# A change to a kernel

A Trainium2 kernel in raw Bass. Each change is traced through the code before it is run; then its result is given, and at the end why.

## The inputs

From the reference program:

~~~python
kernel_name = 'mk_perceiver_d1_seqx_r2_420c5b'
~~~

The reference program's inputs, by name, type and shape:

~~~text
x: float32 [8, 64, 512]
ctx_1024: float32 [8, 1601, 512]
L0_xattn_Wq: float32 [512, 512]
L0_xattn_Wk: float32 [512, 512]
L0_xattn_Wv: float32 [512, 512]
L0_xattn_gru_wih: float32 [1536, 512]
L0_xattn_gru_whh: float32 [1536, 512]
L0_xattn_gru_bih: float32 [1536]
L0_xattn_gru_bhh: float32 [1536]
L0_xattn_slot_norm_w: float32 [512]
L0_xattn_input_norm_w: float32 [512]
L0_attn_Wqkv: float32 [1536, 512]
L0_attn_bqkv: float32 [1536]
L0_attn_Wo: float32 [512, 512]
L0_attn_bo: float32 [512]
L0_ffn_router_w: float32 [512, 8]
L0_ffn_router_b: float32 [8]
L0_ffn_routed_w1: float32 [8, 512, 256]
L0_ffn_routed_w3: float32 [8, 512, 256]
L0_ffn_routed_w2: float32 [8, 256, 512]
L0_ffn_shared_w1: float32 [2, 512, 256]
L0_ffn_shared_w3: float32 [2, 512, 256]
L0_ffn_shared_w2: float32 [2, 256, 512]
~~~

## The kernel

This version passes the check below. Parts that the changes do not touch are left out, as marked.

~~~python
from contextlib import ExitStack
import concourse.bass as bass
from concourse import mybir
F32 = mybir.dt.float32
F16 = mybir.dt.float16
I32 = mybir.dt.int32
ALU = mybir.AluOpType
ACT = mybir.ActivationFunctionType
AX = mybir.AxisListType.X
P = 128
B, K, D, M = 8, 64, 512, 1601
DC = D // P
# ... lines 13 to 20 left out
ROWS = B * K
RT = ROWS // P
# ... lines 23 to 34 left out
NE, NS = 8, 2
# ... lines 36 to 38 left out
class Steps:
    def __init__(self, eng, sem):
        self.eng, self.sem, self.base, self.n = eng, sem, 0, 0
# ... lines 42 to 45 left out
    def after(self, n):
        self.eng.wait_ge(self.sem, self.base + n)
def rsqrt(dve, st, v, y, t):
    st.after(st(dve.tensor_scalar(y.bitcast(I32), v.bitcast(I32), -0.5, MAGIC, ALU.mult, ALU.add)))
    for _ in range(3):
        st.after(st(dve.tensor_tensor(t, y, y, ALU.mult)))
        st.after(st(dve.scalar_tensor_tensor(t, t, -0.5, v, ALU.mult, ALU.mult)))
        st.after(st(dve.scalar_tensor_tensor(y, t, 1.5, y, ALU.add, ALU.mult)))
# ... lines 54 to 61 left out
def normalise(dve, st, src, dst, mv, small, ready):
    var, rstd, tmp = (small[:, j] for j in range(3))
    st.after(st(dve.tensor_scalar(var, mv[:, :, 1], LN_EPS, None, ALU.add)))
    rsqrt(dve, st, var, rstd, tmp)
    for t in range(RT):
        dve.tensor_scalar(dst[:, t], src[:, t], mv[:, t, 0:1], rstd[:, t:t + 1], ALU.subtract,
                          ALU.mult).then_inc(ready, 1)
# ... lines 69 to 87 left out
def prepare_weights(nc, w, c, dram, slots, xr, big):
    sems = []
    with ExitStack() as ctx:
        def sb(name, shape, dt=F32):
            return ctx.enter_context(nc.sbuf_tensor(name, shape, dt))
        def sem(name):
            sems.append(nc.alloc_semaphore(name=name))
            return sems[-1]
        bank = ctx.enter_context(nc.psum_tensor("w_bank", [P, 8, 512], F32))
# ... lines 97 to 168 left out
        def _(pool):
# ... lines 170 to 175 left out
            pool.affine_select(out=c.ident32[:], in_=c.ident32[:], compare_op=ALU.not_equal, fill=1.0,
                               base=0, pattern=[[-1, P]], channel_multiplier=1).then_inc(consts_done, 1)
# ... lines 178 to 180 left out
        def _(act):
# ... lines 182 to 189 left out
            def folded_row(f):
                act.wait_ge(folded_f32, f + 1)
                act.copy(fold_dst(f, 0), f32row[:, f % 2]).then_inc(folded_hi, 1)
            for kind, k in order:
                if kind == "fold":
                    folded_row(k)
                    if k == TURN_X:
                        for t in range(RT):
                            act.wait_ge(xT_done, t + 1)
                            act.copy(slots[:, t].rearrange("p c r -> p (c r)"), bank[:, 2 + t % 2, :]).then_inc(h0_ready, 1)
# ... lines 200 to 211 left out
        def _(dve):
            st = Steps(dve, dve_done)
            def split_raw(j):
# ... lines 215 to 217 left out
                dve.scalar_tensor_tensor(lo, src, WS, hi, ALU.mult, ALU.subtract).then_inc(qkv_split, 1)
            def turned_block(t):
                dve.wait_ge(turned_hi, t + 1)
                dve.scalar_tensor_tensor(turn_dst(t, 1), turned_view(t), WS, turn_dst(t, 0), ALU.mult,
                                         ALU.subtract).then_inc(turned_lo, 1)
            def folded_row(f):
# ... lines 224 to 226 left out
                if f < DC:
                    dve.scalar_tensor_tensor(f32row[:, f % 2], bank[:, f % 2, :], w_slot[:, f:f + 1], w_in_row,
                                             ALU.mult, ALU.mult).then_inc(folded_f32, 1)
                else:
                    dc = (f - DC) % DC
                    dve.tensor_scalar(f32row[:, f % 2], bank[:, f % 2, :], w_in[:, dc:dc + 1], None,
                                      ALU.mult).then_inc(folded_f32, 1)
            def folded_low(f):
                dve.wait_ge(folded_hi, f + 1)
                dve.tensor_tensor(fold_dst(f, 1), f32row[:, f % 2], fold_dst(f, 0), ALU.subtract).then_inc(folded_lo, 1)
# ... lines 237 to 242 left out
            st(dve.tensor_scalar(vecs[:, 0:2 * DC], vecs[:, 0:2 * DC], 1.0 / WS, None, ALU.mult))
            st(dve.tensor_tensor(c.b_rz[:], bih[:, 0:8], bhh[:, 0:8], ALU.add))
# ... lines 245 to 308 left out
def slot_attention(nc, w, c, dram, slots, rows, big, e):
    with ExitStack() as ctx:
        def sb(name, shape, dt=F32):
            return ctx.enter_context(nc.sbuf_tensor(name, shape, dt))
        def sem(name):
            return ctx.enter_context(nc.semaphore(name))
# ... lines 315 to 376 left out
        def _(sp):
# ... lines 378 to 386 left out
            for n in range(NS):
# ... lines 388 to 390 left out
        def _(act):
            def slots_out(n, src):
                act.copy(hs[n][:, 0], src).then_inc(h_hi[n], 1)
                act.activation(hn_xn[n][:, 0:DC * K].rearrange("p (c k) -> p c k", c=DC), src,
                               ACT.Square).then_inc(h_sq[n], 1)
            def first_slots(pair, n):
                slots_out(n, whole(pair, n))
                act.copy(h[n][:], whole(pair, n)).then_inc(h_first[n], 1)
# ... lines 399 to 402 left out
            def tile_out(pair, n, t):
                act.wait_ge(tile_turned[n], pair * MT + t + 1)
                act.copy(ctxT[n][:, t].rearrange("p s c m -> p (s c m)").bitcast(F32),
                         score[n][:, t % 2 * 512:t % 2 * 512 + 512]).then_inc(turned_out[n], 1)
            def exponentials(n, step):
                act.wait_ge(shifted[n], step)
                act.activation(e32[n], e32[n], ACT.Exp, scale=SLOT_SCALE).then_inc(expd[n], 1)
            def attn_high(n, step):
                act.wait_ge(attn_f32[n], step)
                act.copy(attn[n][:, 0], e32[n]).then_inc(attn_hi[n], 1)
# ... lines 413 to 471 left out
        def _(dve):
            st = Steps(dve, dve_done)
            def slots_low(n, event, src):
                dve.wait_ge(h_hi[n], event)
                dve.tensor_tensor(hs[n][:, 1], src, hs[n][:, 0], ALU.subtract).then_inc(h_lo[n], 1)
            def norms(pair, n, a, b):
                dve.wait_ge(squares[n], pair * MT + b)
                st.after(st(dve.tensor_scalar(ssq[n][:, a:b], ssq[n][:, a:b], 1.0 / D, RMS_EPS, ALU.mult, ALU.add)))
                rsqrt(dve, st, ssq[n][:, a:b], rrow[n][:, a:b], rtmp[n][:, a:b])
            def low_tiles(pair, a, b):
                for t in range(a, b):
                    dve.wait_ge(tile_high, pair * MT + t + 1)
                    dve.scalar_tensor_tensor(ctxn[1][:, t, 1], raw(1, t), rrow[1][:, t:t + 1], ctxn[1][:, t, 0],
                                             ALU.mult, ALU.subtract).then_inc(tile_split[1], 1)
            def split_tiles(n, a, b):
                high = {}
                for t in range(a, b + 1):
                    if t < b:
                        high[t] = st(dve.tensor_scalar(ctxn[n][:, t, 0], raw(n, t), rrow[n][:, t:t + 1], None, ALU.mult))
                    if t > a:
                        st.after(high[t - 1])
                        dve.scalar_tensor_tensor(ctxn[n][:, t - 1, 1], raw(n, t - 1), rrow[n][:, t - 1:t],
                                                 ctxn[n][:, t - 1, 0], ALU.mult, ALU.subtract).then_inc(tile_split[n], 1)
            def q_out(n, step):
                v, y, t = (small[n][:, j] for j in range(3))
                dve.wait_ge(q_done[n], step)
                st.after(st(dve.tensor_scalar(v, score[n][:, 768:832], WS * WS / D, RMS_EPS * WS * WS, ALU.mult, ALU.add)))
                rsqrt(dve, st, v, y, t)
                st.after(st(dve.tensor_tensor(f32t[n][:], score[n][:, 512:768].rearrange("p (c k) -> p c k", c=DC),
                                              y.unsqueeze(1).to_broadcast([P, DC, K]), ALU.mult)))
                st.after(st(dve.tensor_copy(qs[n][:, 0], f32t[n][:])))
                dve.tensor_tensor(qs[n][:, 1], f32t[n][:], qs[n][:, 0], ALU.subtract).then_inc(q_split[n], 1)
            def softmax_shift(n, step):
                s = score[n][:, 0:MT * K].rearrange("p (t k) -> p t k", k=K)
                dve.wait_ge(scored[n], step)
                st.after(st(dve.tensor_reduce(rowmax[n][:], s, AX, ALU.max)))
                dve.tensor_tensor(e32[n], s, rowmax[n][:].unsqueeze(2).to_broadcast([P, MT, K]),
                                  ALU.subtract).then_inc(shifted[n], 1)
            def softmax_norm(n, step):
                dve.wait_ge(expd[n], step)
                st.after(st(dve.tensor_reduce(rowsum[n][:], e32[n], AX, ALU.add)))
                st.after(st(dve.reciprocal(rowsum[n][:], rowsum[n][:])))
                dve.scalar_tensor_tensor(e32[n], e32[n], AS, rowsum[n][:].unsqueeze(2).to_broadcast([P, MT, K]),
                                         ALU.mult, ALU.mult).then_inc(attn_f32[n], 1)
            def softmax_low(n, step):
                dve.wait_ge(attn_hi[n], step)
                dve.tensor_tensor(attn[n][:, 1], e32[n], attn[n][:, 0], ALU.subtract).then_inc(attn_lo[n], 1)
            def attn_sums(n, step):
                s = attn_sum[n]
                st.after(st(dve.tensor_reduce(s[:], e32[n][:, 0:MT - 1].rearrange("p t k -> p k t"), AX, ALU.add)))
                dve.tensor_tensor(s[0:TAIL], s[0:TAIL], e32[n][0:TAIL, MT - 1], ALU.add).then_inc(attn_summed[n], 1)
            def update_out(n, step):
                r = small[n][:, 0]
                dve.wait_ge(updated[n], step)
                st.after(st(dve.tensor_scalar(r, score[n][:, 256:320], RMS_EPS * AS, None, ALU.add)))
                st.after(st(dve.reciprocal(r, r)))
                st.after(st(dve.tensor_tensor(f32t[n][:], score[n][:, 0:256].rearrange("p (c k) -> p c k", c=DC),
                                              r.unsqueeze(1).to_broadcast([P, DC, K]), ALU.mult)))
                st.after(st(dve.tensor_copy(us[n][:, 0], f32t[n][:])))
                dve.tensor_tensor(us[n][:, 1], f32t[n][:], us[n][:, 0], ALU.subtract).then_inc(u_split[n], 1)
            def gates_in(n, step):
                dve.wait_ge(gated[n], step)
                for part, dst, bias in ((0, rz[n], c.b_rz), (1, hn_xn[n], c.b_n)):
                    ins = dve.scalar_tensor_tensor(dst.rearrange("p (c k) -> p c k", k=K),
                                                   gate[n][:, part, :].rearrange("p (c k) -> p c k", k=K), 1.0 / WS,
                                                   bias[:].unsqueeze(2).to_broadcast([P, 2 * DC, K]), ALU.mult, ALU.add)
                ins.then_inc(gates_f32[n], 1)
            def candidate(n, step):
                f = f32t[n][:].rearrange("p c k -> p (c k)")
                dve.wait_ge(rz_tanh[n], step)
                st.after(st(dve.scalar_tensor_tensor(f, rz[n][:, 0:256], 1.0, hn_xn[n][:, 0:256], ALU.add, ALU.mult)))
                dve.scalar_tensor_tensor(f, f, 0.5, hn_xn[n][:, 256:512], ALU.mult, ALU.add).then_inc(cand_sum[n], 1)
            def new_slots(n, step, dst):
                diff, z = (rz[n][:, a:a + 256].rearrange("p (c k) -> p c k", c=DC) for a in (0, 256))
                dve.wait_ge(cand_tanh[n], step)
                st.after(st(dve.tensor_tensor(diff, h[n][:], cand[n][:], ALU.subtract)))
                st.after(st(dve.scalar_tensor_tensor(diff, z, 1.0, diff, ALU.add, ALU.mult)))
                dve.scalar_tensor_tensor(dst, diff, 0.5, cand[n][:], ALU.mult, ALU.add).then_inc(h_new[n], 1)
            def pair_rounds(pair, has_next):
                st.base, st.n = MT + 2 * 11 + pair * PAIR_OWN, 0
# ... lines 552 to 622 left out
        def _(pe):
# ... lines 624 to 668 left out
            def update(step, n):
# ... lines 670 to 672 left out
                first = True
                for dc in range(DC):
                    for t in range(MT):
                        for a, b in split_passes(lambda i: ctxn[n][0:rows[t], t, i, dc * P:(dc + 1) * P],
                                                 lambda i: attn[n][0:rows[t], i, t]):
                            mm = pe.matmul(score[n][:, dc * K:(dc + 1) * K], a, b, start=first, stop=True,
                                           skip_group_check=True)
                            first = False
# ... lines 681 to 719 left out
def project_qkv(nc, c, dram, slots, rows, folded, wT, woT, big):
    with ExitStack() as ctx:
        def sb(name, shape, dt=F32):
            return ctx.enter_context(nc.sbuf_tensor(name, shape, dt))
        def sem(name):
            return ctx.enter_context(nc.semaphore("p_" + name))
        bank = ctx.enter_context(nc.psum_tensor("p_bank", [P, 8, 512], F32))
        xn = slots[:].rearrange("p t c r -> p t (c r)")
        xT = sb("p_xT", [P, 2, DC, ROWS], F16)
# ... lines 729 to 735 left out
        wo_in, b_in, h_rows, x_rows, xn_ready, x_turned, x_hi, x_lo, turned, turned_hi, turned_lo, \
            b_turned, b_out, projected, proj_out, moved, dve_done = (sem(n) for n in (
                "wo_in", "b_in", "h_rows", "x_rows", "xn_ready", "x_turned", "x_hi", "x_lo", "turned",
# ... lines 739 to 755 left out
        def _(act):
# ... lines 757 to 765 left out
            for t in range(RT):
                act.wait_ge(x_turned, t + 1)
                act.copy(xT[:, 0, :, t * P:(t + 1) * P], bank[:, t, :].rearrange("p (c r) -> p c r", c=DC)).then_inc(x_hi, 1)
# ... lines 769 to 775 left out
        def _(dve):
            st = Steps(dve, dve_done)
            dve.wait_ge(big.x_in, 16)
            for t in range(RT):
                dve.wait_ge(h_rows, t + 1)
                dve.tensor_tensor(rows[:, t], bank[:, t, :], rows[:, t], ALU.add).then_inc(x_rows, 1)
            dve.wait_ge(x_rows, RT)
            layernorm(dve, st, rows, xn, stats, mv, small, xn_ready)
            def turned_low(j):
                dve.wait_ge(turned_hi, j + 1)
                dve.scalar_tensor_tensor(turned_dst(j, 1), bank[:, 4 + j % 4, :].rearrange("p (c g) -> p c g", c=DC),
                                         WS, turned_dst(j, 0), ALU.mult, ALU.subtract).then_inc(turned_lo, 1)
            for j in range(AHEAD):
                turned_low(j)
            for t in range(RT):
                dve.wait_ge(x_hi, t + 1)
                dve.tensor_tensor(xT[:, 1, :, t * P:(t + 1) * P], bank[:, t, :].rearrange("p (c r) -> p c r", c=DC),
                                  xT[:, 0, :, t * P:(t + 1) * P], ALU.subtract).then_inc(x_lo, 1)
# ... lines 794 to 798 left out
        def _(pe):
# ... lines 800 to 820 left out
            pe.wait_ge(x_lo, RT)
# ... lines 822 to 824 left out
            for j in range(NJ):
# ... lines 826 to 830 left out
                for dc in range(DC):
                    for a, b in split_passes(lambda i: wT[:, i, dc, j * P:(j + 1) * P], lambda i: xT[:, i, dc, :]):
# ... lines 833 to 835 left out
def head_attention(nc, c, dram, slots, rows, folded, woT, big, ex):
    qT, kT, vT = folded
    with ExitStack() as ctx:
        def sb(name, shape, dt=F32):
            return ctx.enter_context(nc.sbuf_tensor(name, shape, dt))
        def sem(name):
            return ctx.enter_context(nc.semaphore("t_" + name))
# ... lines 843 to 845 left out
        yb = ctx.enter_context(nc.psum_tensor("t_y", [P, 512], F32))
# ... lines 847 to 880 left out
        def _(act):
            def side_by_side(src, k):
                return src[:, :, 64 * k:64 * k + 64].rearrange("e c (m r) -> e m c r", r=4)
            def q_block(k):
                if k >= 2:
                    act.wait_ge(scored, k - 1)
                act.copy(q_heads[:, k % 2].rearrange("e m (c r) -> e m c r", r=4), side_by_side(qT, k)).then_inc(q_ready, 1)
            def v_block(k):
                if k >= 2:
                    act.wait_ge(v_turned, k - 1)
                act.copy(v_heads[:, k % 2].rearrange("e g (h c r) -> e (g h) c r", h=2, r=4),
                         side_by_side(vT, k)).then_inc(v_ready, 1)
            def v_in(k):
# ... lines 894 to 896 left out
                act.copy(v[:, k % 2].rearrange("p g e -> p (g e)"), vb[:, 0:GB * HD]).then_inc(v_out, 1)
            def probs_turned(k):
                for j in range(2):
# ... lines 900 to 902 left out
                    act.copy(pT[:, k % 2, 4 * j:4 * j + 4, :].rearrange("p g q -> p (g q)"), probT[:, j, :]).then_inc(pT_out, 1)
            def vals_high(t):
                act.wait_ge(moved[t], 64)
                act.copy(valsS[:, 0, :, t * P:(t + 1) * P], valsT[:, :, t * P:(t + 1) * P]).then_inc(vals_hi, 1)
            def exponentials(k):
                act.wait_ge(shifted, k + 1)
                ek = e[:, k % 2].rearrange("p g k -> p (g k)")
                act.activation(ek, ek, ACT.Exp, scale=HEAD_SCALE).then_inc(expd, 1)
# ... lines 911 to 929 left out
        def _(dve):
            st = Steps(dve, dve_done)
            def add_bo():
                dve.wait_ge(bo_in, 16)
                for t in range(RT):
                    dve.tensor_tensor(rows[:, t], rows[:, t], bo_row[:], ALU.add).then_inc(bo_added, 1)
            def shift(k):
                s = score[:, k % 2, :].rearrange("p (g k) -> p g k", k=64)
                dve.wait_ge(scored, k + 1)
                st.after(st(dve.tensor_reduce(stat[:, k % 2, 0], s, AX, ALU.max)))
                dve.tensor_tensor(e[:, k % 2], s, stat[:, k % 2, 0].unsqueeze(2).to_broadcast([P, GB, 64]),
                                  ALU.subtract).then_inc(shifted, 1)
            def norm(k):
                dve.wait_ge(expd, k + 1)
                total = stat[:, k % 2, 1]
                st.after(st(dve.tensor_reduce(total, e[:, k % 2], AX, ALU.add)))
                st.after(st(dve.reciprocal(total, total)))
# ... lines 947 to 950 left out
                for g in range(2):
                    half = slice(64 * g, 64 * g + 64)
                    ins = dve.tensor_tensor(prob[half, k % 2, :, half], e[half, k % 2],
                                            total[half].unsqueeze(2).to_broadcast([64, GB, 64]), ALU.mult)
# ... lines 955 to 961 left out
            def vals_low(t):
                dve.wait_ge(vals_hi, t + 1)
                dve.tensor_tensor(valsS[:, 1, :, t * P:(t + 1) * P], valsT[:, :, t * P:(t + 1) * P],
                                  valsS[:, 0, :, t * P:(t + 1) * P], ALU.subtract).then_inc(vals_lo, 1)
            def add_y(t):
                dve.wait_ge(y_done, t + 1)
                dve.wait_ge(bo_added, RT)
                dve.scalar_tensor_tensor(rows[:, t], yb[:], 1.0 / WS, rows[:, t], ALU.mult, ALU.add).then_inc(y_out, 1)
# ... lines 970 to 990 left out
        def _(pe):
# ... lines 992 to 1026 left out
            def project(t):
# ... lines 1028 to 1031 left out
                for dc in range(DC):
                    for a, b in split_passes(lambda i: valsS[:, i, dc, t * P:(t + 1) * P], lambda i: woT[:, i, dc, :]):
                        mm = pe.matmul(yb[:], a, b, start=(n == 0), stop=(n == 3 * DC - 1))
# ... lines 1035 to 1054 left out
    eng.dma_start(e.raw[:, slot, 2].rearrange("p (c n) -> p c n", c=src.shape[1]), src).then_inc(e.w2_in[slot], 16)
def experts(nc, c, dram, rows, out, e):
    with ExitStack() as ctx:
        def sb(name, shape, dt=F32):
            return ctx.enter_context(nc.sbuf_tensor(name, shape, dt))
        def sem(name):
            return ctx.enter_context(nc.semaphore("e_" + name))
        yb = ctx.enter_context(nc.psum_tensor("e_y", [P, RT, D], F32))
        hid = ctx.enter_context(nc.psum_tensor("e_hid", [P, 2, HH, ROWS], F32))
        xn = sb("e_xn", [P, RT, D])
        xT = sb("e_xT", [P, DC, ROWS])
        xs = sb("e_xs", [P, 2, DC, ROWS], F16)
        small = sb("e_small", [P, 3, RT])
        rw = sb("e_rw", [P, DC, NE])
        rb_row = sb("e_rb_row", [P, NE])
        rank = sb("e_rank", [P, NE])
        lg = sb("e_lg", [P, RT, NE])
        key = sb("e_key", [P, RT, NE])
        pick1 = sb("e_pick1", [P, RT, NE])
        pick2 = sb("e_pick2", [P, RT, NE])
        rest = sb("e_rest", [P, RT, NE])
        col = sb("e_col", [P, 4, RT])
        gT = sb("e_gT", [NE, 2, ROWS], F16)
        sel = sb("e_sel", [NE, NE, P], F16)
        gate_row = sb("e_gate_row", [P, NE, ROWS])
        raw = e.raw
        ws = sb("e_ws", [P, 2, 2, 3, 1024], F16)
        th = sb("e_th", [P, HH * ROWS])
        gs = sb("e_gs", [P, 2, 2, HH, ROWS], F16)
        x_ready, x_turned, x_out, x_hi, x_lo, r_in, routed, router_out, gexp_in, gexp_out, gates_out, g_turned, gT_hi, gT_lo, \
            spread, spread_out, w13_hi, w13_lo, w2_hi, w2_lo, hid_done, tanhd, hid_read, g_f32, g_hi, g_lo, y_done, y_last, y_out, o_out, \
            consts, dve_done = (sem(n) for n in (
                "x_ready", "x_turned", "x_out", "x_hi", "x_lo", "r_in", "routed", "router_out", "gexp_in", "gexp_out",
                "gates_out", "g_turned", "gT_hi", "gT_lo", "spread", "spread_out", "w13_hi", "w13_lo", "w2_hi", "w2_lo", "hid_done", "tanhd",
                "hid_read", "g_f32", "g_hi", "g_lo", "y_done", "y_last", "y_out", "o_out", "consts", "dve_done"))
        def experts_in_turn(eng, base, body):
            for n in range(NS):
                body(n, 0, n % 2, n, False)
            with eng.Fori(0, NE // 2 - 1) as i:
                base(i)
                for u in range(2):
                    body(NS + 2 * i + u, i + 1, u, 2 * i + u, True)
            base(NE // 2 - 1)
            for u in range(2):
                body(NS + NE - 2 + u, NE // 2, u, NE - 2 + u, True)
        def left(n, ahead):
            return not isinstance(n, int) or n + ahead < NS + NE
        block = ctx.enter_context(nc.Block())
        @block.sync
        def _(sp):
            sp.dma_start(rw[:], dram.router_w.rearrange("(c p) n -> p c n", p=P)).then_inc(r_in, 16)
            sp.dma_start(rb_row[:], dram.router_b.partition_broadcast(P)).then_inc(r_in, 16)
            with sp.Fori(0, NE // 2) as i:
                for u in range(2):
                    n = NS + 2 * i + u
                    sp.wait_ge(w13_lo, n - 1)
                    load_w13(sp, dram.routed, 2 * i + u, e, u)
                    sp.wait_ge(w2_lo, n - 1)
                    load_w2(sp, dram.routed, 2 * i + u, e, u)
            for t in range(RT):
                sp.wait_ge(y_out, t + 1)
                sp.dma_start(out.rearrange("b k d -> (b k) d")[t * P:(t + 1) * P, :], rows[:, t]).then_inc(o_out, 16)
            sp.wait_ge(o_out, 16 * RT)
        @block.gpsimd
        def _(pool):
            for n in range(NE):
                pool.memset(rank[:, n:n + 1], float(NE - n)).then_inc(consts, 1)
        @block.scalar
        def _(act):
            def high_w13(n, turn, slot):
                act.wait_ge(e.w13_in[slot], (turn + 1) * 32)
                if not isinstance(n, int) or n >= 2:
                    act.wait_ge(hid_done, n - 1)
                act.activation(ws[:, slot, 0, 0:2], raw[:, slot, 0:2], ACT.Copy, scale=WS).then_inc(w13_hi, 1)
            def high_w2(n, turn, slot):
                act.wait_ge(e.w2_in[slot], (turn + 1) * 16)
                if not isinstance(n, int) or n >= 2:
                    act.wait_ge(y_done, n - 1)
                act.activation(ws[:, slot, 0, 2], raw[:, slot, 2], ACT.Copy, scale=WS).then_inc(w2_hi, 1)
            high_w13(0, 0, 0)
# ... lines 1135 to 1146 stand in the diff
                               scale=0.5 / (WS * WS)).then_inc(spread_out, 1)
            def expert(n, turn, slot, ex, is_routed):
                act.wait_ge(hid_done, n + 1)
# ... lines 1150 to 1156 stand in the diff
                        gates_spread(m)
                act.wait_ge(g_f32, n + 1)
# ... lines 1159 to 1164 stand in the diff
        @block.vector
        def _(dve):
            st = Steps(dve, dve_done)
            normalise(dve, st, rows, xn, e.mv, small, x_ready)
            def low_w13(n, slot):
                dve.wait_ge(w13_hi, n + 1)
                dve.scalar_tensor_tensor(ws[:, slot, 1, 0:2], raw[:, slot, 0:2], WS, ws[:, slot, 0, 0:2], ALU.mult,
                                         ALU.subtract).then_inc(w13_lo, 1)
            def low_w2(n, slot):
                dve.wait_ge(w2_hi, n + 1)
# ... lines 1175 to 1215 stand in the diff
                    dve.tensor_tensor(th[:], th[:], h3, ALU.mult).then_inc(hid_read, 1)
                    dve.wait_ge(hid_read, n + 1)
                    gr = gate_row[:, bass.ds(ex, 1)].rearrange("p a t -> p (a t)").unsqueeze(1).to_broadcast([P, HH, ROWS])
                    dve.tensor_tensor(th[:].rearrange("p (c t) -> p c t", c=HH), th[:].rearrange("p (c t) -> p c t", c=HH),
                                      gr, ALU.mult).then_inc(g_f32, 1)
                else:
                    dve.scalar_tensor_tensor(th[:], th[:], 0.5 * GS / (WS * WS), h3, ALU.mult, ALU.mult).then_inc(hid_read, 1)
                    dve.wait_ge(hid_read, n + 1)
                    dve.nop().then_inc(g_f32, 1)
                if left(n, 1):
                    low_w2(n + 1, 1 - slot)
# ... lines 1227 to 1236 stand in the diff
                dve.scalar_tensor_tensor(rows[:, t], yb[:, t, :], 1.0 / (WS * GS), rows[:, t], ALU.mult,
                                         ALU.add).then_inc(y_out, 1)
        @block.tensor
        def _(pe):
            for t in range(RT):
                pe.wait_ge(x_ready, t + 1)
# ... lines 1243 to 1255 stand in the diff
                if not (isinstance(n, int) and n == 0):
                    pe.wait_ge(hid_read, n)
                for j in range(2):
                    for hc in range(HH):
                        k = 0
                        for dc in range(DC):
                            at = dc * HH * P + hc * P
                            for a, b in split_passes(lambda i: ws[:, slot, i, j, at:at + P], lambda i: xs[:, i, dc, :]):
                                mm = pe.matmul(hid[:, j, hc, :], a, b, start=(k == 0), stop=(k == 3 * DC - 1))
                                k += 1
                mm.then_inc(hid_done, 1)
            def down(n, slot, first, last):
                pe.wait_ge(w2_hi, n + 1)
                pe.wait_ge(w2_lo, n + 1)
                pe.wait_ge(g_hi, n + 1)
                pe.wait_ge(g_lo, n + 1)
                for t in range(RT):
                    k = 0
                    for hc in range(HH):
                        for a, b in split_passes(lambda i: gs[:, slot, i, hc, t * P:(t + 1) * P],
                                                 lambda i: ws[:, slot, i, 2, hc * D:(hc + 1) * D]):
                            mm = pe.matmul(yb[:, t, :], a, b, start=(first and k == 0), stop=(last and k == 5),
                                           skip_group_check=True)
                            k += 1
                    if last:
# ... lines 1281 to 1289 stand in the diff
            mm.then_inc(g_turned, 1)
            pe.wait_ge(gT_lo, 1)
            def spread_gates(n):
                if n >= RT:
                    pe.wait_ge(spread_out, n - RT + 1)
                for i in range(2):
                    mm = pe.matmul(yb[:, (n + 2) % RT, :], sel[:, n, :], gT[:, i], start=(i == 0), stop=(i == 1))
# ... lines 1297 to 1303 stand in the diff
                for u in range(2):
                    n = NS + 2 * i + u
                    hidden(n, u)
                    down(n - 1, (u + 1) % 2, False, False)
            down(NS + NE - 1, 1, False, True)
class Named:
    pass
def perceiver_kernel(nc, x, ctx_1024, Wq, Wk, Wv, gru_wih, gru_whh, gru_bih, gru_bhh, slot_norm_w, input_norm_w,
                     Wqkv, bqkv, Wo, bo, router_w, router_b, routed_w1, routed_w3, routed_w2,
                     shared_w1, shared_w3, shared_w2, out):
    dram = Named()
    dram.x, dram.ctx, dram.Wq, dram.Wk, dram.Wv = x, ctx_1024, Wq, Wk, Wv
    dram.gru_wih, dram.gru_whh, dram.gru_bih, dram.gru_bhh = gru_wih, gru_whh, gru_bih, gru_bhh
    dram.slot_norm_w, dram.input_norm_w = slot_norm_w, input_norm_w
    dram.Wqkv, dram.bqkv, dram.Wo, dram.bo = Wqkv, bqkv, Wo, bo
    dram.router_w, dram.router_b = router_w, router_b
    dram.routed, dram.shared = (routed_w1, routed_w3, routed_w2), (shared_w1, shared_w3, shared_w2)
    with ExitStack() as ctx:
        def sb(name, shape, dt):
            return ctx.enter_context(nc.sbuf_tensor(name, shape, dt))
        def sem(name):
            return ctx.enter_context(nc.semaphore(name))
        c = Named()
        c.ident32, c.ident16 = sb("ident32", [P, P], F32), sb("ident16", [P, P], F16)
        c.ones32, c.ones16 = sb("ones32", [P, P], F32), sb("ones16", [P, P], F16)
        c.b_rz, c.b_n = sb("b_rz", [P, 2 * DC], F32), sb("b_n", [P, 2 * DC], F32)
        slots = sb("slots", [P, RT, DC, P], F32)
        rows = sb("rows", [P, RT, D], F32)
        big = Named()
        big.ctxT = [sb(f"ctxT{n}", [P, MT, 2, DC, P], F16) for n in range(2)]
        big.tail = [sb(f"tail{n}", [P, D], F32) for n in range(2)]
        big.ctx_in = [[sem(f"ctx_in{g}_{n}") for n in range(2)] for g in range(2)]
        big.ssq = [sb(f"ssq{n}", [P, MT], F32) for n in range(2)]
        big.squares = [sem(f"squares{n}") for n in range(2)]
        big.wqkv_in = sem("wqkv_in")
        big.x_in = sem("x_again_in")
        e = Named()
        e.raw = words(big.ctxT[1])[:, 0:6 * 1024].rearrange("p (s j n) -> p s j n", s=2, j=3)
        e.stats = sb("e_stats", [P, RT, 6], F32)
        e.mv = sb("e_mv", [P, RT, 2], F32)
        e.w13_in = [sem(f"w13_in{slot}") for slot in range(2)]
        e.w2_in = [sem(f"w2_in{slot}") for slot in range(2)]
        with ExitStack() as inner:
            w = Named()
            w.A = inner.enter_context(nc.sbuf_tensor("A", [P, 2, DC, D], F16))
            w.Bt = inner.enter_context(nc.sbuf_tensor("Bt", [P, 2, DC, G3], F16))
            w.whhT = inner.enter_context(nc.sbuf_tensor("whhT", [P, 2, DC, G3], F16))
            prepare_weights(nc, w, c, dram, slots, rows, big)
            slot_attention(nc, w, c, dram, slots, rows, big, e)
        with ExitStack() as inner:
            folded = [inner.enter_context(nc.sbuf_tensor(name, [P, HC, ROWS], F32)) for name in ("qT", "kT", "vT")]
            wqkvT = folded[2][:].rearrange("p c t -> p (c t)").bitcast(F16)[:, 0:2 * DC * G3]\
                .rearrange("p (s c g) -> p s c g", s=2, c=DC)
            folded = [f[0:HD] for f in folded]
            woT = inner.enter_context(nc.sbuf_tensor("woT", [P, 2, DC, D], F16))
            project_qkv(nc, c, dram, slots, rows, folded, wqkvT, woT, big)
            head_attention(nc, c, dram, slots, rows, folded, woT, big, e)
        experts(nc, c, dram, rows, out, e)
_INS = ['x', 'ctx_1024', 'L0_xattn_Wq', 'L0_xattn_Wk', 'L0_xattn_Wv', 'L0_xattn_gru_wih', 'L0_xattn_gru_whh',
        'L0_xattn_gru_bih', 'L0_xattn_gru_bhh', 'L0_xattn_slot_norm_w', 'L0_xattn_input_norm_w', 'L0_attn_Wqkv',
        'L0_attn_bqkv', 'L0_attn_Wo', 'L0_attn_bo', 'L0_ffn_router_w', 'L0_ffn_router_b', 'L0_ffn_routed_w1',
        'L0_ffn_routed_w3', 'L0_ffn_routed_w2', 'L0_ffn_shared_w1', 'L0_ffn_shared_w3', 'L0_ffn_shared_w2']
_OUTS = [((8, 64, 512), 'float32')]
def kernel(**inputs):
    import numpy as _np
    import concourse.bacc as _bacc
    from concourse import mybir as _mybir
    from concourse.bass_utils import run_bass_kernel_spmd as _run
    nc = _bacc.Bacc("TRN2", target_bir_lowering=False, num_devices=1)
    arrays, args = {}, []
    for name in _INS:
        a = _np.ascontiguousarray(inputs[name])
        arrays[f"in_{name}_dram"] = a
        args.append(nc.dram_tensor(f"in_{name}_dram", a.shape, _mybir.dt.from_np(a.dtype), kind="ExternalInput").ap())
    for i, (shape, dtype) in enumerate(_OUTS):
        dt = _mybir.dt.from_np(_np.dtype(dtype))
        args.append(nc.dram_tensor(f"out_{i}_dram", shape, dt, kind="ExternalOutput").ap())
    perceiver_kernel(nc, *args)
    r = _run(nc, [arrays], core_ids=[0])
    got = tuple(r.results[0][f"out_{i}_dram"] for i in range(len(_OUTS)))
    return got[0]
~~~

## The check

Each version is built for the chip and then run in the instruction-level simulator with its race detector on. The run must end, and the outputs must be finite and agree with the reference within bounds. A version can fail by a data race, a semaphore race, a deadlock, NaN or inf, wrong values, a read of memory that it has not written, or a refusal by the build. The simulator fills memory that was never written with NaN and refuses most reads of bytes that still belong to an earlier tile.

## Change 1, to the kernel above

~~~diff
--- before.py
+++ after.py
@@ -1135,12 +1135,11 @@
             high_w2(0, 0, 0)
             for t in range(RT):
                 act.wait_ge(x_turned, t + 1)
+                act.copy(xs[:, 0, :, t * P:(t + 1) * P], yb[:, t, :].rearrange("p (c r) -> p c r", c=DC)).then_inc(x_hi, 1)
+            for t in range(RT):
+                act.wait_ge(x_lo, t + 1)
                 act.copy(xT[:, :, t * P:(t + 1) * P], yb[:, t, :].rearrange("p (c r) -> p c r", c=DC)).then_inc(x_out, 1)
-            act.wait_ge(x_out, RT)
-            act.copy(xs[:, 0], xT[:]).then_inc(x_hi, 1)
             high_w13(1, 0, 1)
-            act.wait_ge(gexp_in, 1)
-            act.activation(lg[:], lg[:], ACT.Exp).then_inc(gexp_out, 1)
             def gates_spread(n):
                 act.wait_ge(spread, n + 1)
                 act.activation(gate_row[:, n], yb[:, (n + 2) % RT, :], ACT.Copy,
@@ -1150,7 +1149,7 @@
                 if not isinstance(n, int) or n >= 1:
                     act.wait_ge(g_lo, n)
                 act.activation(th[:], hid[:, 0].rearrange("p c t -> p (c t)"), ACT.Tanh, scale=0.5 / WS).then_inc(tanhd, 1)
-                if isinstance(n, int) and n == 0:
+                if isinstance(n, int) and n == 1:
                     act.wait_ge(g_turned, 1)
                     act.activation(gT[:, 0], yb[0:NE, 1, :], ACT.Copy, scale=GS).then_inc(gT_hi, 1)
                     for m in range(NE):
@@ -1159,6 +1158,9 @@
                 act.copy(gs[:, slot, 0], th[:].rearrange("p (c t) -> p c t", c=HH)).then_inc(g_hi, 1)
                 if left(n, 1):
                     high_w2(n + 1, turn + slot, 1 - slot)
+                if isinstance(n, int) and n == 0:
+                    act.wait_ge(gexp_in, 1)
+                    act.activation(lg[:], lg[:], ACT.Exp).then_inc(gexp_out, 1)
                 if left(n, 2):
                     high_w13(n + 2, turn + 1, slot)
             experts_in_turn(act, lambda i: None, expert)
@@ -1175,41 +1177,43 @@
                 dve.scalar_tensor_tensor(ws[:, slot, 1, 2], raw[:, slot, 2], WS, ws[:, slot, 0, 2], ALU.mult,
                                          ALU.subtract).then_inc(w2_lo, 1)
             low_w13(0, 0)
-            dve.wait_ge(x_hi, 1)
-            dve.tensor_tensor(xs[:, 1], xT[:], xs[:, 0], ALU.subtract).then_inc(x_lo, 1)
+            for t in range(RT):
+                dve.wait_ge(x_hi, t + 1)
+                dve.tensor_tensor(xs[:, 1, :, t * P:(t + 1) * P], yb[:, t, :].rearrange("p (c r) -> p c r", c=DC),
+                                  xs[:, 0, :, t * P:(t + 1) * P], ALU.subtract).then_inc(x_lo, 1)
+            low_w13(1, 1)
+            low_w2(0, 0)
             st(dve.tensor_copy(sel[:], c.ident32[0:NE, 0:NE].unsqueeze(2).to_broadcast([NE, NE, P])))
-            dve.wait_ge(r_in, 32)
-            dve.wait_ge(routed, 1)
-            dve.wait_ge(consts, NE)
             def wide(a):
                 return a.unsqueeze(2).to_broadcast([P, RT, NE])
             ranks = rank[:].unsqueeze(1).to_broadcast([P, RT, NE])
-            st.after(st(dve.tensor_tensor(lg[:], yb[:, 0, 0:RT * NE].rearrange("p (t n) -> p t n", n=NE),
-                                          rb_row[:].unsqueeze(1).to_broadcast([P, RT, NE]), ALU.add)))
             def first_largest(values, largest, pick):
                 st.after(st(dve.tensor_reduce(largest, values, AX, ALU.max)))
                 st.after(st(dve.tensor_tensor(key[:], values, wide(largest), ALU.is_equal)))
                 st.after(st(dve.tensor_tensor(key[:], key[:], ranks, ALU.mult)))
                 st.after(st(dve.tensor_reduce(col[:, 3], key[:], AX, ALU.max)))
                 st.after(st(dve.tensor_tensor(pick, key[:], wide(col[:, 3]), ALU.is_equal)))
-            first_largest(lg[:], col[:, 0], pick1[:])
-            st.after(st(dve.scalar_tensor_tensor(rest[:], pick1[:], -1e30, lg[:], ALU.mult, ALU.add)))
-            first_largest(rest[:], col[:, 1], pick2[:])
-            st.after(st(dve.tensor_tensor(pick1[:], pick1[:], pick2[:], ALU.add)))
-            dve.tensor_tensor(lg[:], lg[:], wide(col[:, 0]), ALU.subtract).then_inc(gexp_in, 1)
-            dve.wait_ge(gexp_out, 1)
-            st.after(st(dve.tensor_tensor(lg[:], lg[:], pick1[:], ALU.mult)))
-            st.after(st(dve.tensor_reduce(col[:, 2], lg[:], AX, ALU.add)))
-            st.after(st(dve.reciprocal(col[:, 2], col[:, 2])))
-            dve.tensor_tensor(lg[:], lg[:], wide(col[:, 2]), ALU.mult).then_inc(gates_out, 1)
-            low_w13(1, 1)
-            low_w2(0, 0)
-            before = st.n
+            def gates():
+                dve.wait_ge(r_in, 32)
+                dve.wait_ge(routed, 1)
+                dve.wait_ge(consts, NE)
+                st.after(st(dve.tensor_tensor(lg[:], yb[:, 0, 0:RT * NE].rearrange("p (t n) -> p t n", n=NE),
+                                              rb_row[:].unsqueeze(1).to_broadcast([P, RT, NE]), ALU.add)))
+                first_largest(lg[:], col[:, 0], pick1[:])
+                st.after(st(dve.scalar_tensor_tensor(rest[:], pick1[:], -1e30, lg[:], ALU.mult, ALU.add)))
+                first_largest(rest[:], col[:, 1], pick2[:])
+                st.after(st(dve.tensor_tensor(pick1[:], pick1[:], pick2[:], ALU.add)))
+                dve.tensor_tensor(lg[:], lg[:], wide(col[:, 0]), ALU.subtract).then_inc(gexp_in, 1)
+                dve.wait_ge(gexp_out, 1)
+                st.after(st(dve.tensor_tensor(lg[:], lg[:], pick1[:], ALU.mult)))
+                st.after(st(dve.tensor_reduce(col[:, 2], lg[:], AX, ALU.add)))
+                st.after(st(dve.reciprocal(col[:, 2], col[:, 2])))
+                dve.tensor_tensor(lg[:], lg[:], wide(col[:, 2]), ALU.mult).then_inc(gates_out, 1)
             def expert(n, turn, slot, ex, is_routed):
                 dve.wait_ge(tanhd, n + 1)
                 h1, h3 = (hid[:, j].rearrange("p c t -> p (c t)") for j in range(2))
                 st.after(st(dve.scalar_tensor_tensor(th[:], th[:], 1.0, h1, ALU.add, ALU.mult)))
-                if isinstance(n, int) and n == 0:
+                if isinstance(n, int) and n == 1:
                     dve.wait_ge(gT_hi, 1)
                     dve.scalar_tensor_tensor(gT[:, 1], yb[0:NE, 1, :], GS, gT[:, 0], ALU.mult, ALU.subtract).then_inc(gT_lo, 1)
                 if is_routed:
@@ -1227,10 +1231,15 @@
                 dve.wait_ge(g_hi, n + 1)
                 dve.tensor_tensor(gs[:, slot, 1], th[:].rearrange("p (c t) -> p c t", c=HH), gs[:, slot, 0],
                                   ALU.subtract).then_inc(g_lo, 1)
+                if isinstance(n, int) and n == 0:
+                    gates()
                 if left(n, 2):
                     low_w13(n + 2, slot)
+            first = []
             def between(i):
-                st.base, st.n = before + NS + 2 * i, 0
+                if not first:
+                    first.append(st.n)
+                st.base, st.n = first[0] + 2 * i, 0
             experts_in_turn(dve, between, expert)
             for t in range(RT):
                 dve.wait_ge(y_last, t + 1)
@@ -1243,13 +1252,6 @@
                 for dc in range(DC):
                     mm = pe.transpose(yb[:, t, dc * P:(dc + 1) * P], xn[:, t, dc * P:(dc + 1) * P], c.ident32[:])
                 mm.then_inc(x_turned, 1)
-            pe.wait_ge(x_out, RT)
-            pe.wait_ge(r_in, 32)
-            for t in range(RT):
-                for dc in range(DC):
-                    mm = pe.matmul(yb[:, 0, t * NE:(t + 1) * NE], xT[:, dc, t * P:(t + 1) * P], rw[:, dc],
-                                   start=(dc == 0), stop=(dc == DC - 1))
-            mm.then_inc(routed, 1)
             def hidden(n, slot):
                 pe.wait_ge(w13_hi, n + 1)
                 pe.wait_ge(w13_lo, n + 1)
@@ -1281,9 +1283,17 @@
                         mm.then_inc(y_last, 1)
                 if not last:
                     mm.then_inc(y_done, 1)
-            pe.wait_ge(x_hi, 1)
-            pe.wait_ge(x_lo, 1)
+            pe.wait_ge(x_hi, RT)
+            pe.wait_ge(x_lo, RT)
             hidden(0, 0)
+            pe.wait_ge(x_out, RT)
+            pe.wait_ge(r_in, 32)
+            for t in range(RT):
+                for dc in range(DC):
+                    mm = pe.matmul(yb[:, 0, t * NE:(t + 1) * NE], xT[:, dc, t * P:(t + 1) * P], rw[:, dc],
+                                   start=(dc == 0), stop=(dc == DC - 1))
+            mm.then_inc(routed, 1)
+            hidden(1, 1)
             pe.wait_ge(gates_out, 1)
             for t in range(RT):
                 mm = pe.transpose(yb[0:NE, 1, t * P:(t + 1) * P], lg[:, t], c.ident32[:])
@@ -1297,7 +1307,6 @@
                 mm.then_inc(spread, 1)
             for n in range(NE):
                 spread_gates(n)
-            hidden(1, 1)
             pe.wait_ge(spread_out, NE)
             down(0, 0, True, False)
             with pe.Fori(0, NE // 2) as i:
~~~

### Trace

1. Hunks in order.
- ACT head: per-tile `xs[:, 0, ...]` copies straight from `yb[:, t]` (x_hi now counts to RT), then xT copies gated on x_lo (x_out). The wait `x_out, RT` and the early Exp of `lg` go.
- ACT `expert`: the gT and gate-spread block moves from n == 0 to n == 1; the Exp goes to the end of n == 0.
- DVE head: low halves per tile from `yb`; `low_w13(1, 1)` and `low_w2(0, 0)` come earlier; the routing arithmetic becomes `gates()`.
- DVE `expert`: gT low part at n == 1, `gates()` at the end of n == 0; `between` takes its base from `first`.
- PE: router matmuls after `hidden(0, 0)`; `hidden(1, 1)` ahead of the gate transposes.

2. New operands. `act.copy(xs[:, 0, :, t * P:(t + 1) * P], yb[:, t, :]...)` has shape [P, 4, 128] on both sides, fp32 PSUM in, fp16 SBUF out. The DVE subtract reads one PSUM tensor (`yb`) and one SBUF tensor (`xs[:, 0]`). The Trainium skill's PSUM page permits one PSUM tensor input per VectorE instruction, so this is legal. xT was a plain fp32 copy of the same banks, so the values are the same.

3. PSUM banks in the head: can ACT and DVE meet on one yb bank? PE finishes bank t, x_turned = t+1, ACT copies bank t, x_hi = t+1, DVE reads bank t, x_lo = t+1. For t = 0, ACT moves on to bank 1 while DVE is on bank 0. ACT's second loop returns to bank t only behind `act.wait_ge(x_lo, t + 1)`, when DVE has left it. At t = 3, DVE may be on bank 3 while ACT's second loop is on bank 0. The PSUM page makes even read against read a collision on the same bank and quadrant, and these two waits exclude it.

4. Does PE overwrite yb too early? `hidden(0, 0)` writes only `hid`; yb and hid are 4 banks of 2 KiB each, apart. The router writes bank 0 after `pe.wait_ge(x_out, RT)`, and each xT copy waited for its x_lo, so both readers are finished. xs reads are covered by `x_hi, RT` and `x_lo, RT`. xT and rw are covered by x_out and r_in.

5. Deadlock in the head? DVE runs low_w13(0), four x_lo, then low_w13(1), which needs w13_hi = 2. ACT reaches `high_w13(1, 0, 1)` after four xT copies needing x_lo = 4, which DVE has already issued. `low_w2(0, 0)` needs w2_hi = 1, issued first on ACT. No cycle there.

6. Expert 0. PE: hid_done = 1 needs w13_hi/lo 1 and xs. ACT: tanh, tanhd = 1, then waits g_f32 1. DVE: the th step, hid_read = 1, nop gives g_f32 = 1, then low_w2(1, 1) wants w2_hi = 2. ACT: gs copy, g_hi = 1, high_w2(1) gives w2_hi = 2 with no y_done wait for n = 1. DVE: g_lo = 1, then `gates()` waits routed. PE issued the router after hidden(0), so routed = 1. DVE raises gexp_in; ACT, having finished high_w2(1), runs Exp and raises gexp_out; DVE raises gates_out. Both then go to high_w13(2) and low_w13(2): the former needs hid_done 1 and w13_in[0] = 64, which SP loads after w13_lo >= 1. Every wait has an earlier supplier.

7. Expert 1. PE `hidden(1, 1)` waits w13_hi/lo 2 and hid_read 1, all supplied in steps 5 and 6, and none of them depends on gates. The hid_read increment follows DVE's reads of h1 and h3 and, through tanhd, ACT's read, so hid may be overwritten. Then gates_out 1, transposes into bank 1, g_turned. ACT: hid_done 2, g_lo 1 (th is free), tanh, tanhd = 2, g_turned, gT_hi, then waits spread. DVE: tanhd 2, th step, gT_hi, gT_lo. PE: gT_lo, spread_gates. Could ACT be waiting for g_f32 while PE needs spread_out? No: `gates_spread(m)` precedes `act.wait_ge(g_f32, n + 1)`.

8. Spread banks: n = 0, 1, 2, 3 use banks 2, 3, 0, 1. Bank 0's gate-logit read by DVE ends before gates_out; bank 1's gT reads end before gT_lo. n = 4 returns to bank 2 after spread_out 1, n = 7 to bank 1 after spread_out 4. `down(0, ...)` follows `spread_out, NE`, so all four banks are free. It gives y_done 1, which is what ACT's high_w2(2) waits for after g_hi 2; DVE waits in low_w2(2) for that. PE is not waiting on either of them, since down(0) needs only g_hi/g_lo/w2 values of 1. Next, hidden(2) needs w13_hi/lo 3 and hid_read 2, the latter raised before low_w2(2).

9. Is `gate_row` complete when expert 2 reads it? spread_out 8 reaches PE, then hid_done 3, then ACT's tanhd 3, on which DVE waits. That is an explicit chain. `sel` has no wait of its own, but expert 0's `st.after` waits for a later dve_done count on an engine with one in-order queue, before gT_lo, so PE's read is ordered.

10. Step counts. Did `before + NS` need the new gates steps? Now `first.append(st.n)` happens at the first `between`, after experts 0 and 1 and gates, with base 0 from `Steps.__init__`, so it is the exact total. The visible routed expert has one `st(...)`, two per trip, matching `2 * i`. For i = 0 the base is F, for i = 2 F+4, and the final call with 3 gives F+6; `first` is non-empty then and stays fixed. The bodies of `Steps.__call__` are left out.

11. Removed waits: ACT's own `x_out, RT` guarded a read of xT that no longer exists. DVE's r_in, routed and consts waits moved into `gates()` with their readers (`rb_row`, `yb` bank 0, `rank`). `wide` and `ranks` are defined before the call. lg is written by gates, changed by Exp between gexp_in and gexp_out, and read by PE after gates_out.

12. Weights slots: high_w13(3) waits hid_done 2; SP's w13 for n = 3 waits w13_lo 2, and low_w13(1) coming earlier only relaxes that. gs slot 0 at n = 2 follows y_done 1.

13. Weighing: no fault was found. The riskiest new access is DVE's and ACT's repeated reading of yb banks, closed by `act.wait_ge(x_lo, t + 1)` and PE's `x_out, RT`. The riskiest wait order, the gates exchange across three engines, resolves. The forecast is a pass.

Verdict before the run: it passes the check (chance of passing: 90 in 100).

### Result

The version passed the check.

## Why change 1 passed

A near version failed with a data race:

~~~text
PsumBankConflict: PSUM bank conflict (core 0): Activation READ(e_y) and the earlier DVE READ(e_y) both use PSUM bank 0, partitions 0-31, and nothing orders them: the earlier instruction is DVE instruction #1364 and engine Activation is only synchronized with DVE instructions through #1362.
Prior Instruction I-12857 : DVE TensorTensor wait:S[e_x_hi]>=1 out=[dt.float16@e_xs_set+2048:[[4096, 128], [512, 4], [1, 128]]] in=[dt.float32@e_y_set:[[2048, 128], [1, 512]], dt.float16@e_xs_set:[[4096, 128], [512, 4], [1, 128]]] op=AluOpType.subtract  update:S[e_x_lo]++1
[cut]
~~~

From that version to this one:

~~~diff
--- before.py
+++ after.py
@@ -1138,4 +1138,5 @@
                 act.copy(xs[:, 0, :, t * P:(t + 1) * P], yb[:, t, :].rearrange("p (c r) -> p c r", c=DC)).then_inc(x_hi, 1)
             for t in range(RT):
+                act.wait_ge(x_lo, t + 1)
                 act.copy(xT[:, :, t * P:(t + 1) * P], yb[:, t, :].rearrange("p (c r) -> p c r", c=DC)).then_inc(x_out, 1)
             high_w13(1, 0, 1)
~~~

The easiest place to break was the head of `experts`, where ACT and DVE now both read `yb[:, t, :]`. ACT makes the high half and raises x_hi; DVE subtracts from the same bank and raises x_lo; ACT then reads that bank again for `xT`. The line that keeps it right is `act.wait_ge(x_lo, t + 1)`, so the second read of bank t starts only after DVE has left it.

The near version lacks just that line. Its message names the DVE subtract (`wait:S[e_x_hi]>=1`, output at `e_xs_set+2048`, input bank 0, update `e_x_lo`), the t = 0 low half. The ACT instruction is cut off; the copy into `xT` for t = 0 is likely, since ACT's first read of that bank raises the x_hi that this subtract waits for.

The rule, from the PSUM skill page and the message alike, is that two engines may not use one bank and quadrant unordered, two reads included. Before the change DVE took the low half from `xT` in SBUF, so only ACT read the turned x from these banks.

The moved gates exchange also resolves: `hidden(1, 1)` needs nothing from `gates()`, and in expert 0 the Exp and `gates()` come after both engines finish the g_hi and w2 hand-off. `spread_out, NE` still precedes `down(0, 0, True, False)`. No chip run is shown.

The trace in hindsight. The forecast was right. Step 3 decided it: it named the ACT and DVE reads of one yb bank, the rule on reads against reads, and the x_lo wait that separates them, which is the line the near version lacks. The recount agrees: spread banks 2, 3, 0, 1 with n = 7 back on bank 1 after spread_out 4; step base F, F+4 at i = 2, F+6 at the final call; w13_in[0] at 64 for n = 2. Step 10 rests on the unprinted `Steps.__call__`, and says so. The pass settles, for the simulator, the doubts about the gates exchange, the step base and the reuse of banks.

To carry over. When a change makes a second engine read a PSUM bank directly in place of an SBUF copy, check that every later read of that bank by the first engine waits for the second engine's completion, because unordered reads of one bank and quadrant also collide.
